# A change to a kernel

A Trainium2 kernel in raw Bass. Each change is traced through the code before it is run; then its result is given, and at the end why.

## The inputs

From the reference program:

~~~python
kernel_name = 'mk_perceiver_d2_seqx_r2_59c0d2'
~~~

The reference program's inputs, by name, type and shape:

~~~text
x: float32 [8, 128, 512]
ctx_1024: float32 [8, 2048, 512]
L0_xattn_key_down: float32 [8, 512, 64]
L0_xattn_query_down: float32 [8, 512, 64]
L0_xattn_query_down_bias: float32 [8, 1, 64]
L0_xattn_value_down: float32 [8, 512, 128]
L0_xattn_value_up: float32 [8, 128, 512]
L0_attn_Wq: float32 [512, 1024]
L0_attn_Wk: float32 [512, 1024]
L0_attn_Wv: float32 [512, 512]
L0_attn_Wo: float32 [512, 512]
L0_attn_lambda_q1: float32 [32]
L0_attn_lambda_k1: float32 [32]
L0_attn_lambda_q2: float32 [32]
L0_attn_lambda_k2: float32 [32]
L0_attn_gamma: float32 [512]
L0_attn_beta: float32 [512]
L0_ffn_Wq: float32 [512, 512]
L0_ffn_Wk: float32 [512, 512]
L0_ffn_Wv: float32 [512, 512]
L0_ffn_Wo: float32 [512, 512]
L0_ffn_g1: float32 [512]
L0_ffn_b1: float32 [512]
L0_ffn_g2: float32 [512]
L0_ffn_b2: float32 [512]
L0_ffn_Wg: float32 [512, 8]
L0_ffn_W1: float32 [8, 512, 256]
L0_ffn_W2: float32 [8, 256, 512]
L1_xattn_Wq: float32 [512, 512]
L1_xattn_bq: float32 [512]
L1_xattn_Wk: float32 [512, 512]
L1_xattn_bk: float32 [512]
L1_xattn_Wv: float32 [512, 512]
L1_xattn_bv: float32 [512]
L1_xattn_Wo: float32 [512, 512]
L1_xattn_bo: float32 [512]
L1_attn_Wq: float32 [512, 512]
L1_attn_Wk: float32 [512, 512]
L1_attn_Wv: float32 [512, 512]
L1_attn_Wo: float32 [512, 512]
L1_attn_bo: float32 [512]
L1_attn_proj: float32 [16, 128, 32]
L1_ffn_Win: float32 [512, 64]
L1_ffn_bin_: float32 [64]
L1_ffn_W1: float32 [64, 16]
L1_ffn_b1: float32 [64, 16]
L1_ffn_W2: float32 [64, 16]
L1_ffn_b2: float32 [64]
L1_ffn_Wout: float32 [64, 512]
L1_ffn_bout: float32 [512]
~~~

## The kernel

This version passes the check below. Parts that the changes do not touch are left out, as marked.

~~~python
import math
from contextlib import ExitStack
import concourse.bass as bass
from concourse import mybir
F32 = mybir.dt.float32
I32 = mybir.dt.int32
U32 = mybir.dt.uint32
ALU = mybir.AluOpType
ACT = mybir.ActivationFunctionType
AX = mybir.AxisListType
P = 128
B = 8
D = 512
DC = D // P
NK = 2048
CH = 512
# ... lines 17 to 21 left out
class Ring:
    def __init__(self, banks, full, out, order, loops=True):
        self.banks, self.full, self.out, self.n = banks, full, out, len(order)
        self.at = {key: k for k, key in enumerate(order)}
        assert len(self.at) == len(order) and (self.n % len(banks) == 0 or not loops)
    def bank(self, key):
        return self.banks[self.at[key] % len(self.banks)]
    def count(self, turn, key):
        return turn * self.n + self.at[key] + 1
    def landed(self, turn, key):
        return self.count(turn, key) + len(self.banks)
class SharedRing:
    def __init__(self, banks, order, full, out, by):
        self.banks, self.order, self.full, self.out, self.by = banks, order, full, out, by
        self.at = {key: k for k, key in enumerate(order)}
        assert len(self.at) == len(order)
        done, self.number = {}, {}
        for key in order:
            done[by(key)] = self.number[key] = done.get(by(key), 0) + 1
    def bank(self, key):
        return self.banks[self.at[key] % len(self.banks)]
    def count(self, key):
        return self.number[key]
    def before(self, key):
        at = self.at[key] - len(self.banks)
        return self.order[at] if at >= 0 else None
    def full_of(self, key):
        return self.full[self.by(key)]
    def out_of(self, key):
        return self.out[self.by(key)]
class Chain:
    def __init__(self, engine, sem, per_turn=0, turn=0):
        self.engine, self.sem, self.per_turn, self.base, self.n = engine, sem, per_turn, turn * per_turn, 0
    def __call__(self, instruction):
        self.n += 1
        instruction.then_inc(self.sem, 1)
        self.engine.wait_ge(self.sem, self.base + self.n)
    def hold(self):
        self.engine.sem_inc(self.sem, 1)
        self.n += 1
    def close(self):
        assert self.n == self.per_turn, (self.sem, self.n, self.per_turn)
# ... lines 64 to 66 left out
    def sb(self, name, shape, dtype=F32):
        return self.ctx.enter_context(self.nc.sbuf_tensor(f"{self.phase}_{name}", shape, dtype))
    def ps(self, name, shape, dtype=F32):
        return self.ctx.enter_context(self.nc.psum_tensor(f"{self.phase}_{name}", shape, dtype))
    def sem(self, name):
        return self.ctx.enter_context(self.nc.semaphore(f"{self.phase}_{name}"))
# ... lines 73 to 88 left out
def columns(tile, turn):
    return tile[:, bass.ds(turn, 1), :].rearrange("p a d -> p (a d)")
def load(engine, dst, src, sem):
    engine.dma_start(dst, src.rearrange("(c p) n -> p c n", p=P)).then_inc(sem, 16)
# ... lines 93 to 96 left out
def merged(main, extra):
    out, used = [], 0
    for n, step in enumerate(main):
        out.append(step)
        upto = (n + 1) * len(extra) // len(main)
        out += extra[used:upto]
        used = upto
    return out
def tile_stats(nc, link, x, stats, mv, tmp, rstd, var):
    for b in range(B):
        last = nc.vector.bn_stats(stats[:, b, :], x[:, b, :])
    link(last)
    for b in range(B):
        last = nc.vector.bn_aggr(mv[:, b, :], stats[:, b, :])
# ... lines 111 to 114 left out
def tile_at(tile, turn, n=1):
    return tile[:, bass.ds(turn * n, n)]
def wait_tiles(engine, turn, rings, fill, *reads):
    need = {}
    for key in (fill, *reads):
        ring = next(r for r in rings if key in r.at)
        count = ring.at[key] + 1 + (len(ring.banks) if key is not fill else 0)
        need[ring.out] = (ring.n, max(count, need.get(ring.out, (0, 0))[1]))
    for sem, (per_turn, count) in need.items():
        engine.wait_ge(sem, turn * per_turn + count)
def swishmax_context(nc, x_dram, x_sb, ident, ctx_dram, ctx_t_dram, a):
    H, A, C = 8, 64, 128
    HG = P // A
    NG = H // HG
    NU = B * NG
    KEYS, XES = 6, 6
    with ExitStack() as ctx:
# ... lines 132 to 146 left out
        hidden = s.sb("hidden", [P, D])
        hidden_t = s.sb("hidden_t", [P, DC, P])
        stats, mv = s.sb("stats", [P, B, 6]), s.sb("mv", [P, B, 2])
        var, tmp, rstd, means = (s.sb(n, [P, B]) for n in ("var", "tmp", "rstd", "means"))
        neg_max, total, factor, scale = (s.sb(n, [P, 2, HG, NCH]) for n in ("neg_max", "total", "factor", "scale"))
        row_min, row_sum = s.sb("row_min", [P, HG]), s.sb("row_sum", [P, HG])
        bank = [s.ps(f"bank{n}", [P, CH]) for n in range(4)]
        attended = [s.ps(f"attended{n}", [P, 2, HG * P]) for n in range(2)]
        score = [s.ps(f"score{r}", [P, CH]) for r in range(HG)]
        w_loaded = {name: s.sem("loaded_" + name) for name in ("key", "query", "down", "up")}
        bias_loaded, x_loaded = s.sem("bias_loaded"), s.sem("x_loaded")
        normed_x = s.sem("normed_x")
        ctx_landed = [s.sem(f"ctx_landed{c}") for c in range(NCH)]
        ctx_t_landed = [s.sem(f"ctx_t_landed{c}") for c in range(NCH)]
        full_a, out_a = s.sem("full_a"), s.sem("out_a")
        full_d, out_d = s.sem("full_d"), s.sem("out_d")
        scored = s.sem("scored")
        maxed = s.sem("maxed")
        exped = s.sem("exped")
# ... lines 166 to 168 left out
        factored = s.sem("factored")
# ... lines 170 to 172 left out
        chain, chain_ln = s.sem("chain"), s.sem("chain_ln")
# ... lines 174 to 204 left out
        STEPS = NU * NCH + LAG + 1
        pe_steps = [("key", 0, c) for c in range(NCH)] + [("hidden", 0), ("query", 0)]
        pe_steps += [t for n in range(STEPS) for t in pe_step(n)] + [("output", B - 1)]
        act_steps = [("key", 0, c) for c in range(NCH)] + [t for n in range(STEPS) for t in act_step(n)]
        dve_steps = [("norm", 0), ("hidden", 0), ("query", 0)] + [t for n in range(STEPS) for t in dve_step(n)] + [("output", B - 1)]
        ring = SharedRing(bank, [t for t in pe_steps if t[0] not in ("score", "attend")],
                          {"a": full_a, "d": full_d}, {"a": out_a, "d": out_d},
                          lambda t: "a" if t[0] == "key" or t[0] == "turned" and t[3] == 0 else "d")
# ... lines 213 to 334 left out
                def evicted(key):
                    pe.wait_ge(ring.out_of(key), ring.count(key))
# ... lines 337 to 410 left out
def token_attention(nc, phase, source, ident, a, twin, finish):
    H, HD = 16, 32
# ... lines 413 to 415 left out
    SR = P // HD
    SETS = QT // SR
    NG = H // SR
    SCALE = 1.0 / math.sqrt(HD)
# ... lines 420 to 424 left out
        hidden = s.sb("hidden", [P, 2, D])
        hidden_t = s.sb("hidden_t", [P, 2, DC, P])
        queries_t = s.sb("queries_t", [P, 2, QT, P])
        keys_t = s.sb("keys_t", [P, 2, QT, P])
        values = s.sb("values", [P, 3, D])
        exps = s.sb("exps", [P, 2, SR, SR, P])
        weights = s.sb("weights", [P, 2, H, P])
        weights_t = s.sb("weights_t", [P, 2, H, P])
        heads_t = s.sb("heads_t", [P, NG, P])
# ... lines 434 to 436 left out
        means = s.sb("means", [P, B])
        own_stats, own_mv = s.sb("own_stats", [P, 6]), s.sb("own_mv", [P, 2])
        var, tmp, rstd = s.sb("var", [P, B]), s.sb("tmp", [P, B]), s.sb("rstd", [P, B])
        neg_max = s.sb("neg_max", [P, 2, SR, SR])
        total = s.sb("total", [P, 2, SR, SR])
        scale = s.sb("scale", [P, 2, SR, SR])
# ... lines 443 to 446 left out
        bank_a = [s.ps(f"bank_a{n}", [P, CH]) for n in range(2)]
        bank_d = [s.ps(f"bank_d{n}", [P, CH]) for n in range(2)]
        score = [s.ps(f"score{r}", [P, CH]) for r in range(SR)]
        loaded = s.sem("loaded")
        w_loaded = {name: s.sem("loaded_" + name) for name in w}
        lam_ready = s.sem("lam_ready")
        lam_exped = s.sem("lam_exped")
        normed_x = s.sem("normed_x")
        full_a, out_a = s.sem("full_a"), s.sem("out_a")
        full_d, out_d = s.sem("full_d"), s.sem("out_d")
        scored = s.sem("scored")
        maxed = s.sem("maxed")
        exped = s.sem("exped")
        scaled = s.sem("scaled")
        chain = s.sem("chain")
# ... lines 462 to 468 left out
        def pe_slot(t):
            p, c, o = t < B, 0 <= t - 1 < B, 0 <= t - 2
            out = [("score", t - 1, 0)] * c + [("hidden", t, 0)] * p
            out += [("turned", t - 2, n) for n in range(NG)] * o
            out += [("query", t, n) for n in range(STREAMS)] * p
            out += [("score", t - 1, 1)] * (c and SETS == 2)
            out += ([("key", t, n) for n in range(STREAMS)] + [("value", t, 0)]) * p
            return out + [("heads", t - 2, 0), ("output", t - 2, 0)] * o
        def act_slot(t):
            p, c, o = t < B, 0 <= t - 1 < B, 0 <= t - 2
            out = [("exp", t - 1, 0, 0), ("exp", t - 1, 0, 1)] * c + [("turned", t - 2, 0)] * o
            out += [("exp", t - 1, 0, 2)] * c + [("turned", t - 2, 2)] * o + [("exp", t - 1, 0, 3)] * c
            out += [("query", t, n) for n in range(STREAMS)] * p
            out += [("exp", t - 1, 1, 0), ("exp", t - 1, 1, 1)] * (c and SETS == 2)
            out += [("value", t, 0)] * p
            return out + [("exp", t - 1, 1, 2), ("exp", t - 1, 1, 3)] * (c and SETS == 2)
        def dve_slot(t):
            p, c, o = t < B, 0 <= t - 1 < B, 0 <= t - 2
            out = [("max", t - 1, 0, r) for r in range(SR)] * c + [("hidden", t, 0)] * p
            out += [("turned", t - 2, 1), ("turned", t - 2, 3)] * o
            out += [("scale", t - 1, 0, n) for n in range(SCALES)] * c
            out += [("max", t - 1, 1, r) for r in range(SR)] * (c and SETS == 2)
            out += [("key", t, n) for n in range(STREAMS)] * p
            out += [("scale", t - 1, 1, 0)] * (c and SETS == 2) + [("heads", t - 2, 0)] * o
            out += [("scale", t - 1, 1, 1)] * (c and SETS == 2) + [("output", t - 2, 0)] * o
            return out + [("norm", t + 1)] * (t + 1 < B)
        pe_steps = [x for t in range(B + 2) for x in pe_slot(t)]
        act_steps = [x for t in range(B + 2) for x in act_slot(t)]
        dve_steps = [("norm", 0)] + [x for t in range(B + 2) for x in dve_slot(t)]
        BY_SCALAR = {("query", 0), ("query", 1), ("value", 0), ("turned", 0), ("turned", 2)}
        tiles = [t for t in pe_steps if t[0] != "score"]
        ring_a = Ring(bank_a, full_a, out_a, [t for t in tiles if (t[0], t[2]) in BY_SCALAR], False)
        ring_d = Ring(bank_d, full_d, out_d, [t for t in tiles if (t[0], t[2]) not in BY_SCALAR], False)
        LOADS = 2 + (4 if twin else 0)
# ... lines 503 to 619 left out
                def evicted(key):
                    r = ring_a if key in ring_a.at else ring_d
                    pe.wait_ge(r.out, r.landed(0, key))
# ... lines 623 to 680 left out
        var, tmp, rstd = s.sb("var", [P, B]), s.sb("tmp", [P, B]), s.sb("rstd", [P, B])
        chain = s.sem("chain")
# ... lines 683 to 689 left out
def experts(nc, x_sb, mid, ident, a):
    E, F = 8, 256
    TURNS = 2
    NB = B // TURNS
# ... lines 694 to 706 left out
        var, tmp, rstd, means = (s.sb(n, [P, B]) for n in ("var", "tmp", "rstd", "means"))
# ... lines 708 to 716 left out
        bank_a = [s.ps(f"bank_a{n}", [P, CH]) for n in range(4)]
        bank_d = [s.ps(f"bank_d{n}", [P, CH]) for n in range(4)]
        loaded = s.sem("loaded")
        w1_loaded = [s.sem(f"loaded_w1_{e}") for e in range(E)]
        w2_loaded = [s.sem(f"loaded_w2_{e}") for e in range(E)]
        normed_x = s.sem("normed_x")
        gap_ready = s.sem("gap_ready")
        gap_exped = s.sem("gap_exped")
        full_a, out_a = s.sem("full_a"), s.sem("out_a")
        full_d, out_d = s.sem("full_d"), s.sem("out_d")
        chain, chain_ln = s.sem("chain"), s.sem("chain_ln")
        steps = [("token", n) for n in range(NB)] + [("gate", n) for n in range(NB)]
        steps += [("inner", f) for f in range(FT)] + [("expert", n, e) for e in range(E) for n in range(NB)]
        on_scalar = {t for t in steps if t[0] == "token" or (t[0] == "inner" and t[1] % 2 == 0)}
        ring_a = Ring(bank_a, full_a, out_a, [t for t in steps if t in on_scalar])
        ring_d = Ring(bank_d, full_d, out_d, [t for t in steps if t not in on_scalar])
        LINKS = 2 * NB + 10
        LOADS = 4
# ... lines 735 to 849 left out
def softmax_context(nc, x_sb, ident, ctx_t_dram, a):
    H, HD = 16, 32
    HG = P // HD
    NG = H // HG
    NU = B * NG
    SCALE = 1.0 / math.sqrt(HD)
    KEYS, VALUES, EXPS = 8, 10, 6
    with ExitStack() as ctx:
# ... lines 858 to 877 left out
        score = [s.ps(f"score{r}", [P, CH]) for r in range(HG)]
        loaded = s.sem("loaded")
        w_loaded = {name: s.sem("loaded_" + name) for name in w}
        normed_x = s.sem("normed_x")
        ctx_t_landed = [s.sem(f"ctx_t_landed{c}") for c in range(NCH)]
        full_a, out_a = s.sem("full_a"), s.sem("out_a")
        full_d, out_d = s.sem("full_d"), s.sem("out_d")
        scored = s.sem("scored")
        maxed = s.sem("maxed")
        exped = s.sem("exped")
        spread_out = s.sem("spread_out")
        factored = s.sem("factored")
        scaled = s.sem("scaled")
        heads_full, heads_out = s.sem("heads_full"), s.sem("heads_out")
        chain, chain_ln = s.sem("chain"), s.sem("chain_ln")
        LOADS = 3 + 1
# ... lines 894 to 921 left out
        STEPS = NU * NCH + LAG
        first_tiles = [(what, 0, c) for c in range(NCH) for what in ("key", "value")]
        pe_steps = [("hidden", 0), ("query", 0)] + first_tiles + [t for n in range(STEPS) for t in pe_step(n)] + [("output", B - 1)]
        act_steps = [("value", 0, c) for c in range(NCH)] + [t for n in range(STEPS) for t in act_step(n)]
        dve_steps = [("norm", 0), ("hidden", 0), ("query", 0)] + [("key", 0, c) for c in range(NCH)]
# ... lines 927 to 930 left out
        with nc.Block() as block:
# ... lines 932 to 972 left out
            def _(dve):
# ... lines 974 to 979 left out
                for t in dve_steps:
# ... lines 981 to 1010 left out
                    else:
# ... lines 1012 to 1024 left out
                        elif what == "output":
                            xt = x_sb[:, u, :]
# ... lines 1027 to 1030 left out
            def _(pe):
                def evicted(key):
                    pe.wait_ge(ring.out_of(key), ring.count(key))
                for t in pe_steps:
                    what, u = t[0], t[1]
                    if what == "score":
# ... lines 1037 to 1042 left out
                        for r in range(HG):
                            rows = slice(r * HD, (r + 1) * HD)
                            if n:
                                pe.wait_ge(exped, (n - 1) * HG + r + 1)
                            nc.tensor.matmul(score[r][:], queries_t[rows, b % 2, g, :], keys_t[rows, n % KEYS, :],
                                             start=True, stop=True).then_inc(scored, 1)
# ... lines 1049 to 1065 left out
                    before = ring.before(t)
                    if before is not None:
                        evicted(before)
                    bank_t = ring.bank(t)
                    if what == "key":
                        b, g = divmod(u, NG)
                        c = t[2]
                        pe.wait_ge(w_loaded["k"], 16)
                        pe.wait_ge(ctx_t_landed[c], 16 * (b + 1))
                        for k in range(DC):
                            last = nc.tensor.matmul(bank_t[:], w["k"][:, k, g * P:(g + 1) * P], context_t[:, c, k, :],
                                                    start=k == 0, stop=k == DC - 1)
                    elif what == "value":
                        b, g = divmod(u, NG)
                        c = t[2]
                        pe.wait_ge(w_loaded["v"], 16)
                        pe.wait_ge(ctx_t_landed[c], 16 * (b + 1))
                        for m in range(DC):
                            for k in range(DC):
                                last = nc.tensor.matmul(bank_t[:, m * P:(m + 1) * P], context_t[:, c, k, m * P:(m + 1) * P],
                                                        w["v"][:, k, g * P:(g + 1) * P], start=k == 0, stop=k == DC - 1)
                    elif what == "turned":
                        n, r = u * NCH + t[2], t[3]
                        pe.wait_ge(scaled, n * HG + r + 1)
                        for k in range(DC):
                            last = nc.tensor.transpose(bank_t[:, k * P:(k + 1) * P], exps[:, n % EXPS, r, k * P:(k + 1) * P], ident[:])
                    elif what == "hidden":
                        pe.wait_ge(normed_x, u + 1)
                        for c in range(DC):
                            last = nc.tensor.transpose(bank_t[:, c * P:(c + 1) * P], hidden[:, c * P:(c + 1) * P], ident[:])
                    elif what == "query":
                        evicted(("hidden", u))
                        pe.wait_ge(w_loaded["q"], 16)
                        for m in range(NG):
                            for c in range(DC):
                                last = nc.tensor.matmul(bank_t[:, m * P:(m + 1) * P], w["q"][:, c, m * P:(m + 1) * P], hidden_t[:, c, :],
                                                        start=c == 0, stop=c == DC - 1)
                    elif what == "output":
                        pe.wait_ge(heads_out, (u + 1) * NG)
                        pe.wait_ge(w_loaded["o"], 16)
                        for g in range(NG):
                            last = nc.tensor.matmul(bank_t[:], heads_t[:, u % 2, g, :], w["o"][:, g, :], start=g == 0, stop=g == NG - 1)
# ... lines 1108 to 1351 stand in the diff
    NB = B // TURNS
    UNITS = INNER // 2
    with ExitStack() as ctx:
        s = Space(nc, ctx, "nets")
        w_in = s.sb("w_in", [P, DC, P])
        bias_in = s.sb("bias_in", [P, 1])
        w1, b1, w2 = (s.sb(n, [P, UNITS]) for n in ("w1", "b1", "w2"))
        b2 = s.sb("b2", [P, 1])
        w_out = s.sb("w_out", [P, D])
        bias_out = s.sb("bias_out", [P, D])
        hidden = s.sb("hidden", [P, B, D])
        hidden_t = s.sb("hidden_t", [P, DC, NB * P])
        scalars = s.sb("scalars", [P, NB * P])
        units = s.sb("units", [P, UNITS, NB * P])
        sums = s.sb("sums", [P, 2, NB * P])
        stats, mv = s.sb("stats", [P, B, 6]), s.sb("mv", [P, B, 2])
        var, tmp, rstd = (s.sb(n, [P, B]) for n in ("var", "tmp", "rstd"))
        bank_a = [s.ps(f"bank_a{n}", [P, CH]) for n in range(2)]
        bank_d = [s.ps(f"bank_d{n}", [P, CH]) for n in range(4)]
        bank_s = s.ps("bank_s", [P, NB * P])
        full_s = s.sem("full_s")
        loaded, normed_x, zeroed = s.sem("loaded"), s.sem("normed_x"), s.sem("zeroed")
        full_a, out_a = s.sem("full_a"), s.sem("out_a")
        full_d, out_d = s.sem("full_d"), s.sem("out_d")
        relued, summed, stored = s.sem("relued"), s.sem("summed"), s.sem("stored")
        chain = s.sem("chain")
        ring_a = Ring(bank_a, full_a, out_a, [("token", n) for n in range(NB)])
        ring_d = Ring(bank_d, full_d, out_d, [("output", n) for n in range(NB)])
        LOADS = 2 * 6 + 2
        with nc.Block() as block:
            @block.sync
            def _(sp):
                sp.wait_ge(zeroed, 1)
                for half in range(2):
                    rows = slice(half * M, (half + 1) * M)
                    units_of = slice(half * UNITS, (half + 1) * UNITS)
                    sp.dma_start(w_in[:, :, rows], a["Win"].rearrange("(c p) m -> p c m", p=P)).then_inc(loaded, 16)
                    sp.dma_start(bias_in[rows, :], a["bin"].unsqueeze(1)).then_inc(loaded, 16)
                    for dst, name in ((w1, "W1"), (b1, "b1"), (w2, "W2")):
                        sp.dma_start(dst[rows, :], a[name][:, units_of]).then_inc(loaded, 16)
                    sp.dma_start(w_out[rows, :], a["Wout"]).then_inc(loaded, 16)
                sp.dma_start(b2[0:M, :], a["b2"].unsqueeze(1)).then_inc(loaded, 16)
                sp.dma_start(bias_out[:], broadcast(a["bout"])).then_inc(loaded, 16)
                for i in range(TURNS):
                    sp.wait_ge(out_d, ring_d.landed(i, ("output", NB - 1)))
                    sp.dma_start(out_dram[i * NB:(i + 1) * NB].rearrange("b p d -> p b d"), x_sb[:, i * NB:(i + 1) * NB, :]).then_inc(stored, 16)
                sp.wait_ge(stored, 16 * TURNS)
            @block.gpsimd
            def _(pool):
                nc.gpsimd.memset(b2[:], 0.0).then_inc(zeroed, 1)
            @block.scalar
            def _(act):
                act.sem_inc(out_a, 2)
                act.wait_ge(loaded, 16 * LOADS)
                for i in range(TURNS):
                    for n in range(NB):
                        t = ("token", n)
                        act.wait_ge(full_a, ring_a.count(i, t))
                        nc.scalar.copy(hidden_t[:, :, n * P:(n + 1) * P], ring_a.bank(t)[:].rearrange("p (c q) -> p c q", q=P)).then_inc(out_a, 1)
# ... lines 1411 to 1414 left out
            def _(dve):
# ... lines 1416 to 1422 left out
                for i in range(TURNS):
# ... lines 1424 to 1434 left out
                    for n in range(NB):
                        t = ("output", n)
                        dve.wait_ge(full_d, ring_d.count(i, t))
                        xt = x_sb[:, i * NB + n, :]
# ... lines 1439 to 1461 left out
def perceiver(nc, t, out):
    with ExitStack() as ctx:
        s = Space(nc, ctx, "whole")
        x_sb = s.sb("x", [P, B, D])
        ident = s.sb("ident", [P, P])
# ... lines 1467 to 1524 left out
~~~

## The check

Each version is built for the chip and then run in the instruction-level simulator with its race detector on. The run must end, and the outputs must be finite and agree with the reference within bounds. A version can fail by a data race, a semaphore race, a deadlock, NaN or inf, wrong values, a read of memory that it has not written, or a refusal by the build. The simulator fills memory that was never written with NaN and refuses most reads of bytes that still belong to an earlier tile.

## Change 1, to the kernel above

~~~diff
--- before.py
+++ after.py
@@ -1108,244 +1108,247 @@
                     last.then_inc(ring.full_of(t), 1)
 def kernel_attention(nc, x_sb, ident, a):
     H, HD, M = 16, 32, 128
-    PAIR = 2
     HG = P // HD
     NG = H // HG
     SCALE = 1.0 / math.sqrt(HD)
     EPS = 1e-6
     INV_SQRT_M = 1.0 / math.sqrt(M)
-    W = HD + 1
-    SLOTS = 4
+    QUERY, KEY = 0, 1
     with ExitStack() as ctx:
         s = Space(nc, ctx, "features")
         w = {name: s.sb("w" + name, [P, DC, D]) for name in ("q", "k", "v", "o")}
-        proj = s.sb("proj", [P, NG, HG, M])
+        proj = s.sb("proj", [P, NG, M])
+        group = s.sb("group", [P, HG])
         bias_o = s.sb("bias_o", [P, D])
-        hidden = s.sb("hidden", [P, PAIR, D])
-        hidden_t = s.sb("hidden_t", [P, PAIR, DC, P])
-        side = s.sb("side", [P, PAIR, 2, D])
-        side_t = s.sb("side_t", [P, PAIR, 2, DC, P])
-        squares = s.sb("squares", [P, D])
-        norms = s.sb("norms", [P, PAIR, 2, H])
-        factor = s.sb("factor", [P, PAIR, 2, H])
-        values = s.sb("values", [P, PAIR, H, W])
-        exps = s.sb("exps", [P, SLOTS, HG, M])
-        features = s.sb("features", [P, PAIR, 2, H, M])
-        features_t = s.sb("features_t", [P, PAIR, H, P])
-        sums = s.sb("sums", [P, PAIR, H, W])
-        den = s.sb("den", [P, H])
-        heads = s.sb("heads", [P, PAIR, D])
-        heads_t = s.sb("heads_t", [P, PAIR, DC, P])
+        hidden = s.sb("hidden", [P, 2, D])
+        hidden_t = s.sb("hidden_t", [P, 2, DC, P])
+        side_t = s.sb("side_t", [P, 2, 2, NG, P])
+        squares_t = s.sb("squares_t", [P, 2, 2, NG, P])
+        half_norm = s.sb("half_norm", [P, 2, 2, HG, NG])
+        values = s.sb("values", [P, 2, H, 2 * HD])
+        neg_max, exp_bias = s.sb("neg_max", [P, 2, 2, HG, NG]), s.sb("exp_bias", [P, 2, 2, HG, NG])
+        features = s.sb("features", [P, 2, 2, HG, NG, M])
+        features_t = s.sb("features_t", [P, 2, HG, NG, P])
+        sums = s.sb("sums", [P, 2, H, 2 * HD])
+        inverse = s.sb("inverse", [P, NG, P])
+        heads_t = s.sb("heads_t", [P, NG, P])
         stats, mv = s.sb("stats", [P, B, 6]), s.sb("mv", [P, B, 2])
         var, tmp, rstd, means = (s.sb(n, [P, B]) for n in ("var", "tmp", "rstd", "means"))
-        neg_max = s.sb("neg_max", [P, SLOTS, HG])
-        bank_a = [s.ps(f"bank_a{n}", [P, CH]) for n in range(2)]
-        bank_d = [s.ps(f"bank_d{n}", [P, CH]) for n in range(2)]
-        score = [s.ps(f"score{n}", [P, CH]) for n in range(SLOTS)]
-        loaded = s.sem("loaded")
+        bank = [s.ps(f"bank{n}", [P, CH]) for n in range(4)]
+        score = [s.ps(f"score{r}", [P, CH]) for r in range(HG)]
+        loaded, grouped = s.sem("loaded"), s.sem("grouped")
         w_loaded = {name: s.sem("loaded_" + name) for name in w}
-        zeroed = s.sem("zeroed")
         ones_set = s.sem("ones_set")
         normed_x = s.sem("normed_x")
         full_a, out_a = s.sem("full_a"), s.sem("out_a")
         full_d, out_d = s.sem("full_d"), s.sem("out_d")
-        scored, maxed, exped, featured = s.sem("scored"), s.sem("maxed"), s.sem("exped"), s.sem("featured")
-        squared, factored = s.sem("squared"), s.sem("factored")
+        scored, biased, exped, featured = s.sem("scored"), s.sem("biased"), s.sem("exped"), s.sem("featured")
+        squared = s.sem("squared")
+        biased_x = s.sem("biased_x")
         chain, chain_ln = s.sem("chain"), s.sem("chain_ln")
-        QUERY, KEY = 0, 1
-        def front(j):
-            out = [("hidden", j, 0)]
-            out += [("side", j, QUERY), ("side", j, KEY), ("value", j, 0), ("square", j, QUERY), ("square", j, KEY)]
-            return out + [("side_t", j, QUERY), ("side_t", j, KEY)]
-        def score_steps(j):
-            names = [(q, g) for q in (KEY, QUERY) for g in range(NG)]
-            out = []
-            for n, (q, g) in enumerate(names):
-                out += [("score", j, q * NG + g)] + ([("feature", j, names[n - 1][0] * NG + names[n - 1][1])] if n else [])
-            return out + [("feature", j, QUERY * NG + NG - 1)]
-        def back(j):
-            out = [("sums", j, 0), ("sums", j, 1)] + [("features_t", j, g) for g in range(NG)]
-            return out + [("heads", j, 0), ("heads", j, 1), ("heads_t", j, 0), ("output", j, 0)]
-        steps = front(0) + merged(score_steps(0), front(1)) + merged(score_steps(1), back(0)) + back(1)
-        ON_SCALAR = {("side", QUERY), ("value", 0), ("side_t", QUERY), ("side_t", KEY), ("features_t", 0), ("features_t", 2),
-                     ("sums", 0), ("heads_t", 0)}
-        tiles = [t for t in steps if t[0] not in ("score", "feature", "square")]
-        ring_a = Ring(bank_a, full_a, out_a, [t for t in tiles if (t[0], t[2]) in ON_SCALAR])
-        ring_d = Ring(bank_d, full_d, out_d, [t for t in tiles if (t[0], t[2]) not in ON_SCALAR])
-        SCORES = PAIR * 2 * NG
-        order_of = {t[1:]: k for k, t in enumerate([t for t in steps if t[0] == "score"])}
-        LINKS = PAIR * (2 * 2 + 2 * 2 + 1)
-        LOADS = 1 + H
+        LOADS = 1 + NG
+        def set_no(b, q):
+            return 2 * b + (0 if q == KEY else 1)
+        def pe_slot(t):
+            p, c, o = t < B, 0 <= t - 1 < B, 0 <= t - 2
+            out = [("score", t - 1, KEY)] * c + [("hidden", t, 0)] * p
+            out += [("features_t", t - 2, r) for r in range(HG)] * o + [("side", t, QUERY)] * p
+            out += [("score", t - 1, QUERY)] * c + [("side", t, KEY), ("value", t, 0)] * p
+            out += [("heads", t - 2, 0), ("heads", t - 2, 1)] * o + [("norms", t, QUERY), ("norms", t, KEY)] * p
+            return out + [("sums", t - 1, 0), ("sums", t - 1, 1)] * c + [("output", t - 2, 0)] * o
+        def act_slot(t):
+            p, c, o = t < B, 0 <= t - 1 < B, 0 <= t - 2
+            out = [("exp", t - 1, KEY, 0), ("exp", t - 1, KEY, 1)] * c + [("features_t", t - 2, 0)] * o
+            out += [("exp", t - 1, KEY, 2)] * c + [("features_t", t - 2, 2)] * o + [("exp", t - 1, KEY, 3)] * c
+            out += [("square", t, QUERY)] * p + [("exp", t - 1, QUERY, 0), ("exp", t - 1, QUERY, 1)] * c
+            out += [("square", t, KEY)] * p + [("exp", t - 1, QUERY, 2)] * c + [("value", t, 0)] * p
+            return out + [("exp", t - 1, QUERY, 3)] * c
+        def dve_slot(t):
+            p, c, o = t < B, 0 <= t - 1 < B, 0 <= t - 2
+            out = [("max", t - 1, KEY, r) for r in range(HG)] * c + [("hidden", t, 0)] * p
+            out += [("features_t", t - 2, 1), ("features_t", t - 2, 3)] * o
+            out += [("norm", t + 1)] * (t + 1 < B) + [("feature", t - 1, KEY, 0), ("feature", t - 1, KEY, 1)] * c
+            out += [("side", t, QUERY)] * p + [("feature", t - 1, KEY, 2), ("feature", t - 1, KEY, 3)] * c
+            out += [("max", t - 1, QUERY, r) for r in range(HG)] * c + [("side", t, KEY)] * p
+            out += [("heads", t - 2)] * o + [("norms", t, QUERY), ("norms", t, KEY)] * p
+            out += [("feature", t - 1, QUERY, 0), ("feature", t - 1, QUERY, 1)] * c + [("sums", t - 1, 0), ("sums", t - 1, 1)] * c
+            return out + [("feature", t - 1, QUERY, 2), ("feature", t - 1, QUERY, 3)] * c + [("output", t - 2, 0)] * o
+        pe_steps = [x for t in range(B + 2) for x in pe_slot(t)]
+        act_steps = [x for t in range(B + 2) for x in act_slot(t)]
+        dve_steps = [("norm", 0)] + [x for t in range(B + 2) for x in dve_slot(t)]
+        BY_SCALAR = {("value", 0), ("features_t", 0), ("features_t", 2)}
+        ring = SharedRing(bank, [t for t in pe_steps if t[0] != "score"], {"a": full_a, "d": full_d}, {"a": out_a, "d": out_d},
+                          lambda t: "a" if (t[0], t[2]) in BY_SCALAR else "d")
         with nc.Block() as block:
             @block.sync
             def _(sp):
-                for name in w:
+                load(sp, w["q"][:], a["wq"], w_loaded["q"])
+                for g in range(NG):
+                    sp.dma_start(proj[:, g, :], a["proj"][HG * g:HG * g + HG].rearrange("h d m -> (h d) m")).then_inc(loaded, 16)
+                for name in ("k", "v", "o"):
                     load(sp, w[name][:], a["w" + name], w_loaded[name])
                 sp.dma_start(bias_o[:], broadcast(a["bo"])).then_inc(loaded, 16)
-                sp.wait_ge(zeroed, 1)
-                for h in range(H):
-                    r = h % HG
-                    sp.dma_start(proj[r * HD:(r + 1) * HD, h // HG, r, :], a["proj"][h]).then_inc(loaded, 16)
             @block.gpsimd
             def _(pool):
-                nc.gpsimd.memset(proj[:], 0.0).then_inc(zeroed, 1)
+                nc.gpsimd.memset(group[:], 0.0).then_inc(grouped, 1)
+                pool.wait_ge(grouped, 1)
+                for r in range(HG):
+                    nc.gpsimd.memset(group[r * HD:(r + 1) * HD, r:r + 1], 1.0).then_inc(grouped, 1)
+                    pool.wait_ge(grouped, 2 + r)
                 nc.gpsimd.memset(values[:], 1.0).then_inc(ones_set, 1)
+                pool.wait_ge(loaded, 16 * LOADS)
+                for b in range(B):
+                    pool.wait_ge(normed_x, b + 1)
+                    nc.gpsimd.tensor_tensor(x_sb[:, b, :], x_sb[:, b, :], bias_o[:], ALU.add).then_inc(biased_x, 1)
             @block.scalar
             def _(act):
-                act.sem_inc(out_a, 2)
-                act.sem_inc(exped, SLOTS)
                 act.wait_ge(ones_set, 1)
-                with act.Fori(0, B // PAIR) as i:
-                    for t in steps:
-                        what, j, n = t
-                        if what == "score":
-                            k = order_of[t[1:]]
-                            e = k % SLOTS
-                            act.wait_ge(maxed, i * SCORES + k + 1)
-                            act.wait_ge(featured, i * SCORES + k + 1)
-                            for r in range(HG):
-                                last = nc.scalar.activation(exps[:, e, r, :], score[e][:, r * M:(r + 1) * M], ACT.Exp,
-                                                            bias=neg_max[:, e, r:r + 1])
-                            last.then_inc(exped, 1)
-                        elif what == "square":
-                            act.wait_ge(squared, i * 2 * PAIR + 2 * j + n + 1)
-                            nc.scalar.activation(factor[:, j, n, :], norms[:, j, n, :], ACT.Exp, scale=-0.5).then_inc(factored, 1)
-                        elif t in ring_a.at:
-                            act.wait_ge(full_a, ring_a.count(i, t))
-                            bank = ring_a.bank(t)
-                            if what == "side":
-                                last = nc.scalar.mul(side[:, j, n, :], bank[:], SCALE)
-                            elif what == "value":
-                                last = nc.scalar.copy(values[:, j, :, 0:HD], bank[:].rearrange("p (h d) -> p h d", d=HD))
-                            elif what == "side_t":
-                                last = nc.scalar.copy(side_t[:, j, n], bank[:].rearrange("p (c q) -> p c q", q=P))
-                            elif what == "features_t":
-                                last = nc.scalar.copy(features_t[:, j, HG * n:HG * n + HG, :], bank[:].rearrange("p (h q) -> p h q", q=P))
-                            elif what == "sums":
-                                last = nc.scalar.copy(sums[:, j, 8 * n:8 * n + 8, :], bank[:, 0:8 * W].rearrange("p (h w) -> p h w", w=W))
-                            elif what == "heads_t":
-                                last = nc.scalar.copy(heads_t[:, j], bank[:].rearrange("p (c q) -> p c q", q=P))
-                            last.then_inc(out_a, 1)
+                for t in act_steps:
+                    what, b, n = t[:3]
+                    e = b % 2
+                    if what == "exp":
+                        r = t[3]
+                        act.wait_ge(biased, set_no(b, n) * HG + r + 1)
+                        for g in range(NG):
+                            last = nc.scalar.activation(features[:, e, n, r, g, :], score[r][:, g * M:(g + 1) * M], ACT.Exp,
+                                                        bias=exp_bias[:, e, n, r, g:g + 1])
+                        last.then_inc(exped, 1)
+                    elif what == "square":
+                        act.wait_ge(out_d, ring.count(("side", b, n)))
+                        nc.scalar.activation(squares_t[:, e, n], side_t[:, e, n], ACT.Square).then_inc(squared, 1)
+                    elif what == "value":
+                        act.wait_ge(full_a, ring.count(t))
+                        nc.scalar.copy(values[:, e, :, 0:HD], ring.bank(t)[:].rearrange("p (h d) -> p h d", d=HD)).then_inc(out_a, 1)
+                    elif what == "features_t":
+                        act.wait_ge(full_a, ring.count(t))
+                        nc.scalar.copy(features_t[:, e, n], ring.bank(t)[:].rearrange("p (g q) -> p g q", q=P)).then_inc(out_a, 1)
             @block.vector
             def _(dve):
-                dve.sem_inc(out_d, 2)
-                dve.sem_inc(featured, SLOTS)
                 first = Chain(dve, chain_ln)
+                link = Chain(dve, chain)
                 tile_stats(nc, first, x_sb, stats, mv, tmp[:], rstd[:], var[:])
                 first(nc.vector.tensor_copy(means[:], mv[:, :, 0]))
-                dve.wait_ge(loaded, 16 * LOADS)
-                with dve.Fori(0, B // PAIR) as i:
-                    link = Chain(dve, chain, LINKS, i)
-                    for j in range(PAIR):
-                        b = i * PAIR + j
-                        nc.vector.tensor_scalar(hidden[:, j, :], columns(x_sb, b), tile_at(means, b), tile_at(rstd, b),
+                for t in dve_steps:
+                    what, b = t[0], t[1]
+                    e = b % 2
+                    if what == "norm":
+                        nc.vector.tensor_scalar(hidden[:, e, :], x_sb[:, b, :], means[:, b:b + 1], rstd[:, b:b + 1],
                                                 ALU.subtract, ALU.mult).then_inc(normed_x, 1)
-                    for t in steps:
-                        what, j, n = t
-                        if what == "score":
-                            k = order_of[t[1:]]
-                            e = k % SLOTS
-                            dve.wait_ge(scored, i * SCORES + k + 1)
-                            nc.vector.tensor_reduce(neg_max[:, e, :], score[e][:].rearrange("p (r m) -> p r m", m=M),
-                                                    AX.X, ALU.max, negate=True).then_inc(maxed, 1)
-                        elif what == "feature":
-                            k = order_of[t[1:]]
-                            e, q, g = k % SLOTS, n // NG, n % NG
-                            dve.wait_ge(exped, i * SCORES + k + 1 + SLOTS)
-                            for r in range(HG):
-                                h = HG * g + r
-                                last = nc.vector.tensor_scalar(features[:, j, q, h, :], exps[:, e, r, :], factor[:, j, q, h:h + 1],
-                                                               EPS * INV_SQRT_M, ALU.mult, ALU.add)
-                            last.then_inc(featured, 1)
-                        elif what == "square":
-                            if n == QUERY:
-                                dve.wait_ge(out_a, ring_a.landed(i, ("side", j, n)))
-                            else:
-                                dve.wait_ge(out_d, ring_d.landed(i, ("side", j, n)))
-                            link(nc.vector.tensor_tensor(squares[:], side[:, j, n, :], side[:, j, n, :], ALU.mult))
-                            nc.vector.tensor_reduce(norms[:, j, n, :], squares[:].rearrange("p (h d) -> p h d", d=HD),
-                                                    AX.X, ALU.add).then_inc(squared, 1)
-                            dve.wait_ge(factored, i * 2 * PAIR + 2 * j + n + 1)
-                            link(nc.vector.tensor_scalar(factor[:, j, n, :], factor[:, j, n, :], INV_SQRT_M, None, ALU.mult))
-                        elif t in ring_d.at:
-                            dve.wait_ge(full_d, ring_d.count(i, t))
-                            bank = ring_d.bank(t)
-                            if what == "hidden":
-                                last = nc.vector.tensor_copy(hidden_t[:, j], bank[:].rearrange("p (c q) -> p c q", q=P))
-                            elif what == "side":
-                                last = nc.vector.tensor_scalar(side[:, j, n, :], bank[:], SCALE, None, ALU.mult)
-                            elif what == "features_t":
-                                last = nc.vector.tensor_copy(features_t[:, j, HG * n:HG * n + HG, :], bank[:].rearrange("p (h q) -> p h q", q=P))
-                            elif what == "sums":
-                                last = nc.vector.tensor_copy(sums[:, j, 8 * n:8 * n + 8, :], bank[:, 0:8 * W].rearrange("p (h w) -> p h w", w=W))
-                            elif what == "heads":
-                                view = bank[:, 0:8 * W].rearrange("p (h w) -> p h w", w=W)
-                                link(nc.vector.tensor_scalar(den[:, 8 * n:8 * n + 8], view[:, :, HD], EPS, None, ALU.add))
-                                link(nc.vector.reciprocal(den[:, 8 * n:8 * n + 8], den[:, 8 * n:8 * n + 8]))
-                                last = nc.vector.tensor_tensor(heads[:, j, 8 * n * HD:8 * (n + 1) * HD].rearrange("p (h d) -> p h d", d=HD),
-                                                               view[:, :, 0:HD], den[:, 8 * n:8 * n + 8].unsqueeze(2).broadcast_to([P, 8, HD]), ALU.mult)
-                            elif what == "output":
-                                xt = columns(x_sb, i * PAIR + j)
-                                link(nc.vector.tensor_tensor(xt, xt, bank[:], ALU.add))
-                                last = nc.vector.tensor_tensor(xt, xt, bias_o[:], ALU.add)
-                            last.then_inc(out_d, 1)
-                    link.close()
+                        continue
+                    if what == "max":
+                        q, r = t[2], t[3]
+                        if r == 0:
+                            dve.wait_ge(out_d, ring.count(("norms", b, q)))
+                        dve.wait_ge(scored, set_no(b, q) * HG + r + 1)
+                        link(nc.vector.tensor_reduce(neg_max[:, e, q, r, :], score[r][:].rearrange("p (g m) -> p g m", m=M),
+                                                     AX.X, ALU.max, negate=True))
+                        nc.vector.tensor_tensor(exp_bias[:, e, q, r, :], neg_max[:, e, q, r, :], half_norm[:, e, q, r, :],
+                                                ALU.add).then_inc(biased, 1)
+                        continue
+                    if what == "feature":
+                        q, r = t[2], t[3]
+                        dve.wait_ge(exped, set_no(b, q) * HG + r + 1)
+                        nc.vector.tensor_scalar(features[:, e, q, r], features[:, e, q, r], EPS * INV_SQRT_M, None, ALU.add).then_inc(featured, 1)
+                        continue
+                    if what == "heads":
+                        num, den = ring.bank(("heads", b, 0)), ring.bank(("heads", b, 1))
+                        flat = inverse[:].rearrange("p g q -> p (g q)")
+                        dve.wait_ge(full_d, ring.count(("heads", b, 1)))
+                        link(nc.vector.tensor_scalar(flat, den[:], EPS, None, ALU.add))
+                        link(nc.vector.reciprocal(flat, flat))
+                        nc.vector.tensor_tensor(heads_t[:].rearrange("p g q -> p (g q)"), num[:], flat, ALU.mult).then_inc(out_d, 2)
+                        continue
+                    n = t[2]
+                    dve.wait_ge(full_d, ring.count(t))
+                    bank_t = ring.bank(t)
+                    if what == "hidden":
+                        last = nc.vector.tensor_copy(hidden_t[:, e], bank_t[:].rearrange("p (c q) -> p c q", q=P))
+                    elif what == "side":
+                        last = nc.vector.tensor_scalar(side_t[:, e, n], bank_t[:].rearrange("p (g q) -> p g q", q=P), SCALE, None, ALU.mult)
+                    elif what == "norms":
+                        last = nc.vector.tensor_scalar(half_norm[:, e, n].rearrange("p r g -> p g r"),
+                                                       bank_t[:, 0:H].rearrange("p (g r) -> p g r", r=HG), -0.5, math.log(INV_SQRT_M),
+                                                       ALU.mult, ALU.add)
+                    elif what == "sums":
+                        last = nc.vector.tensor_copy(sums[:, e, 8 * n:8 * n + 8, :], bank_t[:].rearrange("p (h w) -> p h w", w=2 * HD))
+                    elif what == "features_t":
+                        last = nc.vector.tensor_copy(features_t[:, e, n], bank_t[:].rearrange("p (g q) -> p g q", q=P))
+                    elif what == "output":
+                        dve.wait_ge(biased_x, b + 1)
+                        last = nc.vector.tensor_tensor(x_sb[:, b, :], x_sb[:, b, :], bank_t[:], ALU.add)
+                    last.then_inc(out_d, 1)
             @block.tensor
             def _(pe):
-                with pe.Fori(0, B // PAIR) as i:
-                    rings = (ring_a, ring_d)
-                    for t in steps:
-                        what, j, n = t
-                        if what in ("feature", "square"):
-                            continue
-                        if what == "score":
-                            k = order_of[t[1:]]
-                            q, g = n // NG, n % NG
-                            pe.wait_ge(out_a, ring_a.landed(i, ("side_t", j, q)))
-                            pe.wait_ge(loaded, 16 * LOADS)
-                            pe.wait_ge(exped, i * SCORES + k + 1)
-                            nc.tensor.matmul(score[k % SLOTS][:], side_t[:, j, q, g, :], proj[:, g].rearrange("p r m -> p (r m)"),
-                                             start=True, stop=True).then_inc(scored, 1)
-                            continue
-                        reads = {"side": [("hidden", j, 0)], "value": [("hidden", j, 0)], "side_t": [("side", j, n)],
-                                 "sums": [("value", j, 0)], "heads": [("sums", j, n)] + [("features_t", j, g) for g in (2 * n, 2 * n + 1)],
-                                 "heads_t": [("heads", j, 0), ("heads", j, 1)], "output": [("heads_t", j, 0)]}
-                        wait_tiles(pe, i, rings, t, *reads.get(what, []))
-                        r = ring_a if t in ring_a.at else ring_d
-                        bank = r.bank(t)
-                        if what == "hidden":
-                            pe.wait_ge(normed_x, i * PAIR + j + 1)
+                def evicted(key):
+                    pe.wait_ge(ring.out_of(key), ring.count(key))
+                for t in pe_steps:
+                    what, b, n = t
+                    e = b % 2
+                    if what == "score":
+                        k = set_no(b, n)
+                        evicted(("side", b, n))
+                        pe.wait_ge(loaded, 16 * LOADS)
+                        if k:
+                            pe.wait_ge(exped, k * HG)
+                        for g in range(NG):
+                            for r in range(HG):
+                                rows = slice(r * HD, (r + 1) * HD)
+                                last = nc.tensor.matmul(score[r][:, g * M:(g + 1) * M], side_t[rows, e, n, g, :], proj[rows, g, :],
+                                                        start=True, stop=True)
+                                if g == NG - 1:
+                                    last.then_inc(scored, 1)
+                        continue
+                    before = ring.before(t)
+                    if before is not None:
+                        evicted(before)
+                    bank_t = ring.bank(t)
+                    if what == "hidden":
+                        pe.wait_ge(normed_x, b + 1)
+                        for c in range(DC):
+                            last = nc.tensor.transpose(bank_t[:, c * P:(c + 1) * P], hidden[:, e, c * P:(c + 1) * P], ident[:])
+                    elif what == "side":
+                        evicted(("hidden", b, 0))
+                        name = "qk"[n]
+                        pe.wait_ge(w_loaded[name], 16)
+                        for g in range(NG):
                             for c in range(DC):
-                                last = nc.tensor.transpose(bank[:, c * P:(c + 1) * P], hidden[:, j, c * P:(c + 1) * P], ident[:])
-                        elif what in ("side", "value"):
-                            name = "v" if what == "value" else "qk"[n]
-                            pe.wait_ge(w_loaded[name], 16)
-                            for c in range(DC):
-                                last = nc.tensor.matmul(bank[:], hidden_t[:, j, c, :], w[name][:, c, :], start=c == 0, stop=c == DC - 1)
-                        elif what == "side_t":
-                            for c in range(DC):
-                                last = nc.tensor.transpose(bank[:, c * P:(c + 1) * P], side[:, j, n, c * P:(c + 1) * P], ident[:])
-                        elif what == "sums":
-                            pe.wait_ge(featured, i * SCORES + order_of[(j, KEY * NG + 2 * n + 1)] + 1 + SLOTS)
-                            for h in range(8):
-                                last = nc.tensor.matmul(bank[:, h * W:(h + 1) * W], features[:, j, KEY, 8 * n + h, :],
-                                                        values[:, j, 8 * n + h, :], start=True, stop=True)
-                        elif what == "features_t":
-                            pe.wait_ge(featured, i * SCORES + order_of[(j, QUERY * NG + n)] + 1 + SLOTS)
-                            for h in range(HG):
-                                last = nc.tensor.transpose(bank[:, h * P:(h + 1) * P], features[:, j, QUERY, HG * n + h, :], ident[:])
-                        elif what == "heads":
-                            for h in range(8):
-                                last = nc.tensor.matmul(bank[:, h * W:(h + 1) * W], features_t[:, j, 8 * n + h, :],
-                                                        sums[:, j, 8 * n + h, :], start=True, stop=True)
-                        elif what == "heads_t":
-                            for c in range(DC):
-                                last = nc.tensor.transpose(bank[:, c * P:(c + 1) * P], heads[:, j, c * P:(c + 1) * P], ident[:])
-                        elif what == "output":
-                            pe.wait_ge(w_loaded["o"], 16)
-                            for c in range(DC):
-                                last = nc.tensor.matmul(bank[:], heads_t[:, j, c, :], w["o"][:, c, :], start=c == 0, stop=c == DC - 1)
-                        last.then_inc(r.full, 1)
+                                last = nc.tensor.matmul(bank_t[:, g * P:(g + 1) * P], w[name][:, c, g * P:(g + 1) * P], hidden_t[:, e, c, :],
+                                                        start=c == 0, stop=c == DC - 1)
+                    elif what == "value":
+                        pe.wait_ge(w_loaded["v"], 16)
+                        for c in range(DC):
+                            last = nc.tensor.matmul(bank_t[:], hidden_t[:, e, c, :], w["v"][:, c, :], start=c == 0, stop=c == DC - 1)
+                    elif what == "norms":
+                        pe.wait_ge(squared, 2 * b + n + 1)
+                        pe.wait_ge(grouped, 1 + HG)
+                        for g in range(NG):
+                            last = nc.tensor.matmul(bank_t[:, g * HG:(g + 1) * HG], squares_t[:, e, n, g, :], group[:], start=True, stop=True)
+                    elif what == "sums":
+                        evicted(("value", b, 0))
+                        pe.wait_ge(featured, (set_no(b, KEY) + 1) * HG)
+                        for i in range(8):
+                            h = 8 * n + i
+                            last = nc.tensor.matmul(bank_t[:, i * 2 * HD:(i + 1) * 2 * HD], features[:, e, KEY, h % HG, h // HG, :],
+                                                    values[:, e, h, :], start=True, stop=True)
+                    elif what == "features_t":
+                        pe.wait_ge(featured, set_no(b, QUERY) * HG + n + 1)
+                        for g in range(NG):
+                            last = nc.tensor.transpose(bank_t[:, g * P:(g + 1) * P], features[:, e, QUERY, n, g, :], ident[:])
+                    elif what == "heads":
+                        evicted(("sums", b, 1))
+                        for r in range(HG):
+                            evicted(("features_t", b, r))
+                        for g in range(NG):
+                            for r in range(HG):
+                                last = nc.tensor.matmul(bank_t[r * HD:(r + 1) * HD, g * P:(g + 1) * P],
+                                                        sums[:, e, HG * g + r, n * HD:(n + 1) * HD], features_t[:, e, r, g, :],
+                                                        start=True, stop=True)
+                    elif what == "output":
+                        evicted(("heads", b, 1))
+                        pe.wait_ge(w_loaded["o"], 16)
+                        for g in range(NG):
+                            last = nc.tensor.matmul(bank_t[:], heads_t[:, g, :], w["o"][:, g, :], start=g == 0, stop=g == NG - 1)
+                    last.then_inc(ring.full_of(t), 1)
 def scalar_nets(nc, x_sb, out_dram, ident, a):
     M, INNER = 64, 16
     TURNS = 2
~~~

### Trace

1. Hunk inventory.
 - Constants: `PAIR`, `W`, `SLOTS` go; `QUERY, KEY = 0, 1` moves up.
 - SBUF: `proj` becomes [P, NG, M]. New are `group`, `squares_t`, `half_norm`, `exp_bias`, `inverse`. `values`, `features`, `features_t`, `sums`, `heads_t` and `neg_max` are reshaped.
 - PSUM: `bank` ×4 plus `score` ×4, 8 banks in all.
 - Semaphores: `grouped`, `biased`, `biased_x` are new; `zeroed`, `maxed`, `factored` are gone.
 - Step lists become three per-engine slot lists over B+2 slots, with one `SharedRing`.
 - sync: loads reordered, `proj` in 4 DMAs. gpsimd: builds `group`, memsets `values`, adds the bias to `x_sb`.
 - scalar, vector and tensor bodies are rewritten without `Fori`.

2. Space. Per partition: weights 32768, `features` 32768, `features_t` 16384, `side_t`, `squares_t`, `values` and `sums` 8192 each, and about 17 KiB of smaller tiles. That is near 130 KiB, and `x` adds 16 KiB. This is far below about 208 KiB. PSUM is 8 banks of [P, 512] fp32, exactly full.

3. Ring order. Slot 0 gives hidden0, sideQ0, sideK0, value0, normsQ0, normsK0 (0–5). Slot 1 gives 6–13, ending sums(0,0)=12, sums(0,1)=13. Slot 2 gives hidden2=14, features_t(0,0..3)=15–18, sideQ2=19, sideK2=20, value2=21, heads 22 and 23, normsQ2=24, normsK2=25, sums(1,·)=26 and 27, output0=28.
 Does each evictor drain in that order? The "d" subsequence is hidden, ft1, ft3, sideQ, sideK, heads 0/1, normsQ, normsK, sums0, sums1, output. `dve_slot` gives exactly that order. The "a" subsequence is ft0, ft2, value, and `act_slot` agrees. The counts hold.

4. Heads add two at once: `nc.vector.tensor_tensor(heads_t..., num[:], flat, ALU.mult).then_inc(out_d, 2)`. The two tiles are neighbours in the "d" order, so the count goes from N-1 to N+1 and no wait needs the value between. The Trainium skill speaks of compute increments of 1 as the usual case; whether the builder rejects 2 on an engine instruction is not shown, and `act.sem_inc(out_a, 2)` is only a sequencer form. A small risk remains.

5. Deadlock, slot 2.
 - PE score(1,KEY) needs `exped` ≥ 8, all of batch 0, which ACT finishes in slot 1.
 - hidden2 needs index 10, ft0..3 need 11, 12, 13, 14, with `featured` ≥ 5..8 from slot 1.
 - sideQ2 needs ft0, which ACT drains after exp KEY 0 and 1. Those need `biased` from the DVE max steps at the head of its list.
 - score(1,QUERY) needs `exped` ≥ 12; ACT reaches exp KEY 3 after ft2, already issued.
 - sideK2 needs ft1, value2 needs ft2, heads need ft3 and sideQ2.
 - normsQ2 needs sideK2 drained (DVE, after max QUERY, already scored) and `squared` ≥ 5. normsK2 needs value2 drained and `squared` ≥ 6; ACT passes exp QUERY 0..2, all biased before sideK2 on DVE, and value2 is already issued.
 - sums need heads drained; DVE heads waits only on heads1.
 No cycle appears.

6. The ends. Slot 0 has no score, and `ring.before` gives None for indices 0–3; normsQ0 waits for hidden0. In slot 8 there is no production: score(7,·), ft(6), heads, sums(7), output6. Slot 9 holds ft(7), heads, output7. `featured` for batch 7 QUERY is 15*4+n+1, top 64, which DVE reaches in slot 8. Both ends close.

7. Scores. `score[r][:, g * M:(g + 1) * M]` from rows 32r: each row tile r has its own bank, which the skill's warning on row tiles sharing a bank demands. `scored` rises at g=3 for r=0..3; matmuls complete in program order, so r's earlier columns are in. DVE max waits set*4+r+1, ACT waits `biased`, and the next set waits `exped` ≥ 4k. Bank reads by DVE and ACT are thereby ordered.

8. Could `exp_bias` read stale values on DVE? `neg_max` passes through `link`. `half_norm` is awaited by `dve.wait_ge(out_d, ring.count(("norms", b, q)))` at r=0, covering r=1..3. Rewrites two batches later come after the feature step that waited `exped`.

9. Double buffers with e=b%2.
 - `hidden`: norm(2) is issued in slot 1 after hidden1, whose `full_d` follows PE's reads of hidden0.
 - `hidden_t` and `side_t` are rewritten after `full_d` of batch b+2, behind all PE readers of b; square(0) was consumed through `squared`.
 - `features` for batch 2 KEY follows `biased` from slot 3, past PE sums(0) and ft(0).
 - `values`, `sums`, `features_t`: readers are a slot or two earlier on PE, which the `full` waits cover.
 - `heads_t` is single: heads(b+1) waits `full_d` issued after output(b).

10. GpSimd and `x_sb`. Pool waits `loaded` ≥ 80 (4 `proj` + 1 bias, all the increments), then `normed_x` ≥ b+1, so the DVE read of that row is over; `tile_stats` was chained earlier. The output add waits `biased_x` ≥ b+1. Pool touches only SBUF. `group`: each memset waits on the previous, and PE waits `grouped` ≥ 5. `values` is wholly set before `ones_set`, on which ACT waits.

11. Arithmetic. `norms` give column 4g+r, summed over the 32 rows of head 4g+r; the rearrange to `p g r` agrees. exp(score − max − norm/2 + ln(1/√128)) plus EPS/√128 equals the old exps*factor + EPS term. `sums` use 8·64 = 512 columns; the upper 32 are feature sums repeated, so the den tile is the old denominator on each row. `bank_t[r * HD:(r + 1) * HD, ...]` puts head 4g+r at rows 32r, matching `w["o"][:, g, :]`. The `proj` rearrange gives (h d) rows in the same grouping. SCALE stays on both sides.

12. Legality and accumulation. Each DVE instruction has at most one PSUM input: `num` with `flat`, and `x_sb` with `bank_t`. Head matmuls write separate column tiles of one bank with K=128, which is allowed. Each is a single start/stop group on its own columns, so clearing bits harms nothing. The side accumulations run group after group within a bank, never interleaved.

13. Weighing. No ordering hole, cycle or numeric difference emerged. The riskiest new access is `heads_t` and the num/den banks under the double increment; `evicted(("heads", b, 1))` closes its read. The remaining doubt is the +2 increment and unseen builder checks. The forecast is a pass.

Verdict before the run: it passes the check (chance of passing: 86 in 100).

### Result

The version passed the check. It also gave the right result on a Trainium2 chip.

## Why change 1 passed

A near version failed with a data race:

~~~text
RaceCondition: Serialization hazard (Pool instruction with Q7 core 0 writing SBUF partitions 32-47 then Pool instruction with Q7 core 2 writing SBUF partitions 32-47): the earlier instruction is Pool instruction #39 and engine Pool is only synchronized with Pool instructions through #37 when the current instruction issues; two Q7 cores both reading, or both writing, the same 16 SBUF partitions at the same time can corrupt data and hang the Pool engine (seen on trn2 hardware). Make the Pool engine wait for the earlier instruction's completion before it issues the current one.
Earlier instruction:
[cut]
~~~

From that version to this one:

~~~diff
--- before.py
+++ after.py
@@ -1195,4 +1195,5 @@
                 for r in range(HG):
                     nc.gpsimd.memset(group[r * HD:(r + 1) * HD, r:r + 1], 1.0).then_inc(grouped, 1)
+                    pool.wait_ge(grouped, 2 + r)
                 nc.gpsimd.memset(values[:], 1.0).then_inc(ones_set, 1)
                 pool.wait_ge(loaded, 16 * LOADS)
~~~

The change adds Pool memsets with different start partitions, and there it could most easily have broken. Q7 cores are counted from the operand's start partition. For r=1, `group[r * HD:(r + 1) * HD, r:r + 1]` starts at partition 32, so core 0 writes 32-47. `nc.gpsimd.memset(values[:], 1.0)` starts at 0, so core 2 writes 32-47. The tiles are different, but the partitions are the same, and the Trainium skill's page "GPSIMD Engine Reference" says consecutive Pool instructions are no barrier between cores.

What keeps it right is `pool.wait_ge(grouped, 2 + r)` after each small memset. `grouped` is 1 after the full memset, and the waits are for 2, 3, 4 and 5, so all four small memsets are complete before the `values` memset issues. `pool.wait_ge(grouped, 1)` does the same for the full memset before r=0.

The near version lacks only the wait in the loop. Its message names core 0 then core 2 writing 32-47, with Pool synchronised only through #37 and #39 outstanding. Likely #39 is the r=1 memset and the current instruction the `values` memset, the first later printed write that puts core 2 on 32-47; the message is cut before naming it. The rule comes from the message.

The trace in hindsight. The forecast was right. Step 10 touches the deciding place with "each memset waits on the previous" and 1 + 4 = 5 increments of `grouped`. It does not say that different start partitions put different Q7 cores on the same partitions, nor that the last waits guard the `values` memset, a different tile. The risk was thus closed only in part, and step 13 named `heads_t` as riskiest instead. Step 4 left open, without a rule, whether `.then_inc(out_d, 2)` is accepted; the run settles that it builds, simulates and gives the right result on the chip. The ring counts recount correctly: index 24 waits for 20, index 26 for 22, and `featured` tops at 64.

To carry over. When a change adds Pool compute instructions whose operands start at different partitions, map the Q7 cores from each start partition and check for a completion wait or an explicit drain between any two that have different cores both reading, or both writing, the same 16 partitions, even when the tiles differ.
